# Splitting the q/k band-store semaphores of the projection phase into first-part and second/third-part pairs, with the sync engine's stores reordered to match

A Trainium2 kernel in raw Bass, reviewed for correctness before it was run.

## The reference

~~~python
import numpy as np
import jax
import jax.numpy as jnp
def _softmax(x, axis=-1):
    return jax.nn.softmax(x, axis=axis)
def _gelu(x):
    return jax.nn.gelu(x, approximate=True)
def _silu(x):
    return jax.nn.silu(x)
def _sigmoid(x):
    return jax.nn.sigmoid(x)
def _layernorm(x, axis=-1, eps=1e-05):
    m = jnp.mean(x, axis=axis, keepdims=True)
    v = jnp.var(x, axis=axis, keepdims=True)
    return (x - m) / jnp.sqrt(v + eps)
def _scatter_add(tgt, idx, src, axis=0):
    return tgt.at[idx].add(src)
def _segment_sum(src, seg, n):
    return jax.ops.segment_sum(src, seg, n)
kernel_name = 'mk_metaformer_d1_conv_nhwc768_r4_23c597'
def setup_inputs(seed: int=0):
    np.random.seed(seed)
    _w = jnp.asarray
    def _rec_inputs():
        import jax
        import jax.numpy as jnp
        _gk = jax.random.key(seed)
        x = -0.0005058 + 1 * jax.random.normal(jax.random.fold_in(_gk, 1), (2, 48, 48, 192), jnp.float32)
        return x
    x = _rec_inputs()
    def _L0_conv_setup():
        import jax, jax.numpy as jnp
        import numpy as np
        D_MODEL = 192
        D_HEAD = 16
        N_HEADS = D_MODEL // D_HEAD
        KERNEL = 7
        NEG_INF = -1e+30
        def make_neighbourhood_mask(kernel_h, kernel_w, canvas_h, canvas_w):
            h_ramp = jnp.arange(canvas_h)
            w_ramp = jnp.arange(canvas_w)
            h_pos, w_pos = jnp.meshgrid(h_ramp, w_ramp, indexing='ij')
            start_h = jnp.clip(h_pos - kernel_h // 2, 0, canvas_h - kernel_h)[..., None, None]
            end_h = start_h + kernel_h
            start_w = jnp.clip(w_pos - kernel_w // 2, 0, canvas_w - kernel_w)[..., None, None]
            end_w = start_w + kernel_w
            h_range = h_ramp.reshape(1, 1, canvas_h, 1)
            w_range = w_ramp.reshape(1, 1, 1, canvas_w)
            mask = (h_range >= start_h) & (h_range < end_h) & (w_range >= start_w) & (w_range < end_w)
            return mask.reshape(canvas_h * canvas_w, canvas_h * canvas_w)
        key = jax.random.key(seed)
        k1, k2, k3, k4, k5, k6 = jax.random.split(key, 6)
        x = jax.random.normal(k1, (2, 48, 48, D_MODEL), dtype=jnp.float32)
        registers = jax.random.normal(k2, (16, D_MODEL), dtype=jnp.float32)
        scale = 1.0 / np.sqrt(D_MODEL)
        qkv_w = jax.random.normal(k3, (3 * D_MODEL, D_MODEL), dtype=jnp.float32) * scale
        qkv_b = jax.random.normal(k4, (3 * D_MODEL,), dtype=jnp.float32) * 0.01
        out_w = jax.random.normal(k5, (D_MODEL, D_MODEL), dtype=jnp.float32) * scale
        out_b = jax.random.normal(k6, (D_MODEL,), dtype=jnp.float32) * 0.01
        return {'x': x, 'registers': registers, 'qkv_w': qkv_w, 'qkv_b': qkv_b, 'out_w': out_w, 'out_b': out_b}
    _L0_conv_all = _L0_conv_setup()
    _L0_conv_in = {k: v for k, v in _L0_conv_all.items() if k in ('registers', 'qkv_w', 'qkv_b', 'out_w', 'out_b')}
    del _L0_conv_all
    def _L0_ffn_setup():
        import jax, jax.numpy as jnp
        import numpy as np
        DIM = 192
        MOE_INTER = 512
        N_EXPERTS = 16
        TOP_K = 2
        SHARED_INTER = 2 * 512
        ROUTE_SCALE = 1.0
        B, S = (8, 49)
        key = jax.random.key(seed)
        ks = jax.random.split(key, 8)
        sc = 0.02
        return {'x': jax.random.normal(ks[0], (B, S, DIM), jnp.float32), 'gate_w': jax.random.normal(ks[1], (N_EXPERTS, DIM), jnp.float32) * sc, 'w1': jax.random.normal(ks[2], (N_EXPERTS, MOE_INTER, DIM), jnp.float32) * sc, 'w2': jax.random.normal(ks[3], (N_EXPERTS, DIM, MOE_INTER), jnp.float32) * sc, 'w3': jax.random.normal(ks[4], (N_EXPERTS, MOE_INTER, DIM), jnp.float32) * sc, 'sw1': jax.random.normal(ks[5], (SHARED_INTER, DIM), jnp.float32) * sc, 'sw2': jax.random.normal(ks[6], (DIM, SHARED_INTER), jnp.float32) * sc, 'sw3': jax.random.normal(ks[7], (SHARED_INTER, DIM), jnp.float32) * sc}
    _L0_ffn_all = _L0_ffn_setup()
    _L0_ffn_in = {k: v for k, v in _L0_ffn_all.items() if k in ('gate_w', 'w1', 'w2', 'w3', 'sw1', 'sw2', 'sw3')}
    del _L0_ffn_all
    return {'x': x, 'L0_conv_registers': _L0_conv_in['registers'], 'L0_conv_qkv_w': _L0_conv_in['qkv_w'], 'L0_conv_qkv_b': _L0_conv_in['qkv_b'], 'L0_conv_out_w': _L0_conv_in['out_w'], 'L0_conv_out_b': _L0_conv_in['out_b'], 'L0_ffn_gate_w': _L0_ffn_in['gate_w'], 'L0_ffn_w1': _L0_ffn_in['w1'], 'L0_ffn_w2': _L0_ffn_in['w2'], 'L0_ffn_w3': _L0_ffn_in['w3'], 'L0_ffn_sw1': _L0_ffn_in['sw1'], 'L0_ffn_sw2': _L0_ffn_in['sw2'], 'L0_ffn_sw3': _L0_ffn_in['sw3']}
def reference(x, L0_conv_registers, L0_conv_qkv_w, L0_conv_qkv_b, L0_conv_out_w, L0_conv_out_b, L0_ffn_gate_w, L0_ffn_w1, L0_ffn_w2, L0_ffn_w3, L0_ffn_sw1, L0_ffn_sw2, L0_ffn_sw3):
    import jax
    import jax.numpy as jnp
    def _L0_conv_ref(x, registers, qkv_w, qkv_b, out_w, out_b):
        import jax, jax.numpy as jnp
        import numpy as np
        D_MODEL = 192
        D_HEAD = 16
        N_HEADS = D_MODEL // D_HEAD
        KERNEL = 7
        NEG_INF = -1e+30
        def make_neighbourhood_mask(kernel_h, kernel_w, canvas_h, canvas_w):
            h_ramp = jnp.arange(canvas_h)
            w_ramp = jnp.arange(canvas_w)
            h_pos, w_pos = jnp.meshgrid(h_ramp, w_ramp, indexing='ij')
            start_h = jnp.clip(h_pos - kernel_h // 2, 0, canvas_h - kernel_h)[..., None, None]
            end_h = start_h + kernel_h
            start_w = jnp.clip(w_pos - kernel_w // 2, 0, canvas_w - kernel_w)[..., None, None]
            end_w = start_w + kernel_w
            h_range = h_ramp.reshape(1, 1, canvas_h, 1)
            w_range = w_ramp.reshape(1, 1, 1, canvas_w)
            mask = (h_range >= start_h) & (h_range < end_h) & (w_range >= start_w) & (w_range < end_w)
            return mask.reshape(canvas_h * canvas_w, canvas_h * canvas_w)
        n, h, w, _ = x.shape
        nh, e = (N_HEADS, D_HEAD)
        s = h * w
        r = registers.shape[0]
        qkv = x @ qkv_w.T + qkv_b
        qkv = qkv.reshape(n, h, w, 3, nh, e)
        qkv = qkv.transpose(3, 0, 4, 1, 2, 5).reshape(3, n, nh, s, e)
        q, k, v = (qkv[0], qkv[1], qkv[2])
        reg_kv = registers @ qkv_w[D_MODEL:].T + qkv_b[D_MODEL:]
        reg_kv = reg_kv.reshape(r, 2, nh, e).transpose(1, 2, 0, 3)
        reg_k = jnp.broadcast_to(reg_kv[0][None], (n, nh, r, e))
        reg_v = jnp.broadcast_to(reg_kv[1][None], (n, nh, r, e))
        k_cat = jnp.concatenate([k, reg_k], axis=-2)
        v_cat = jnp.concatenate([v, reg_v], axis=-2)
        mask = make_neighbourhood_mask(KERNEL, KERNEL, h, w)
        mask_cat = jnp.concatenate([mask, jnp.ones((s, r), dtype=bool)], axis=-1)
        scale = 1.0 / jnp.sqrt(jnp.asarray(e, dtype=x.dtype))
        scores = jnp.einsum('bnqe,bnke->bnqk', q, k_cat) * scale
        scores = jnp.where(mask_cat[None, None], scores, NEG_INF)
        attn = jax.nn.softmax(scores, axis=-1)
        o = jnp.einsum('bnqk,bnke->bnqe', attn, v_cat)
        o = o.transpose(0, 2, 1, 3).reshape(n, h, w, nh * e)
        return o @ out_w.T + out_b
    def _L0_ffn_ref(x, gate_w, w1, w2, w3, sw1, sw2, sw3):
        import jax, jax.numpy as jnp
        import numpy as np
        DIM = 192
        MOE_INTER = 512
        N_EXPERTS = 16
        TOP_K = 2
        SHARED_INTER = 2 * 512
        ROUTE_SCALE = 1.0
        B, S = (8, 49)
        Bb, Ss, D = x.shape
        xf = x.reshape(-1, D)
        T = xf.shape[0]
        scores = jax.nn.softmax(xf @ gate_w.T, axis=-1)
        topw, topi = jax.lax.top_k(scores, TOP_K)
        topw = topw * ROUTE_SCALE
        comb = jnp.zeros((T, N_EXPERTS), xf.dtype).at[jnp.arange(T)[:, None], topi].set(topw)
        h = jax.nn.silu(jnp.einsum('td,eid->tei', xf, w1)) * jnp.einsum('td,eid->tei', xf, w3)
        h = h * comb[:, :, None]
        y = jnp.einsum('tei,edi->td', h, w2)
        z = jax.nn.silu(xf @ sw1.T) * (xf @ sw3.T) @ sw2.T
        return (y + z).reshape(Bb, Ss, D)
    def _gn(v, G=32, eps=1e-05):
        B_, H_, W_, C_ = v.shape
        g = v.reshape(B_, H_, W_, G, C_ // G)
        m = jnp.mean(g, axis=(1, 2, 4), keepdims=True)
        s = jnp.var(g, axis=(1, 2, 4), keepdims=True)
        return ((g - m) / jnp.sqrt(s + eps)).reshape(v.shape)
    def _ln_c(v, eps=1e-06):
        m = jnp.mean(v, axis=-1, keepdims=True)
        s = jnp.var(v, axis=-1, keepdims=True)
        return (v - m) / jnp.sqrt(s + eps)
    def _ln_t(v, eps=1e-05):
        m = jnp.mean(v, axis=-1, keepdims=True)
        s = jnp.var(v, axis=-1, keepdims=True)
        return (v - m) / jnp.sqrt(s + eps)
    def _to_tokens(v):
        B_, H_, W_, C_ = v.shape
        return v.reshape(B_, H_ * W_, C_)
    def _from_tokens(t, like):
        return t.reshape(like.shape)
    x = x + _L0_conv_ref(_ln_c(x), L0_conv_registers, L0_conv_qkv_w, L0_conv_qkv_b, L0_conv_out_w, L0_conv_out_b)
    t = _to_tokens(x)
    t = t + _L0_ffn_ref(_ln_t(t), L0_ffn_gate_w, L0_ffn_w1, L0_ffn_w2, L0_ffn_w3, L0_ffn_sw1, L0_ffn_sw2, L0_ffn_sw3)
    x = _from_tokens(t, x)
    return x
_drawn_inputs = setup_inputs
def setup_inputs(seed=0):
    import zlib
    import numpy as np
    out = dict(_drawn_inputs(seed))
    spreads = {}
    factors = {'L0_conv_qkv_b': 5.792,
     'L0_conv_out_b': 5.43,
     'L0_ffn_gate_w': 8.0,
     'L0_ffn_w1': 8.0,
     'L0_ffn_w2': 8.0,
     'L0_ffn_w3': 8.0,
     'L0_ffn_sw1': 8.0,
     'L0_ffn_sw2': 8.0,
     'L0_ffn_sw3': 8.0}
    for name, (base, spread) in spreads.items():
        noise = np.random.default_rng([zlib.crc32(name.encode()), seed]).standard_normal(out[name].shape)
        drawn = base * np.exp(spread * noise) if base else spread * noise
        out[name] = jnp.asarray(drawn.astype(out[name].dtype))
    for name, factor in factors.items():
        out[name] = (out[name] * factor).astype(out[name].dtype)
    return out
~~~

## The kernel before

This version passed the check below.

Parts that the change does not touch are left out, as marked.

~~~python
import itertools
import concourse.bass as bass
from concourse import mybir
from contextlib import ExitStack
def metaformer_block(nc, x, kv_reg_t, wqk, bqk, wv, bv, wo, bo, gate_t, w13a, w13b, w2, sw13, sw2,
                     ident, tri, mask_q, mask_k, token_ids, iota_e, iota_s, list_init, out):
    f32, bf16, i32 = mybir.dt.float32, mybir.dt.bfloat16, mybir.dt.int32
    ALU, ACT, AX = mybir.AluOpType, mybir.ActivationFunctionType, mybir.AxisListType
    ds = bass.ds
    D, SIDE, NB = 192, 48, 12
    BAND = 8 * SIDE
    T = NB * BAND
    NT = T // 128
    QR, QC, HALO = 8, 16, 3
    KR, KC = QR + 2 * HALO, QC + 2 * HALO
    NREG, H, E = 16, 12, 16
    NKEY = KR * KC
    CH = 110
    KW = 3 * CH
    PADT = HALO * SIDE
    KC0 = [min(max(QC * c - HALO, 0), SIDE - KC) for c in range(3)]
    KC_STEP = KC0[1]
    assert KC0 == [0, KC_STEP, 2 * KC_STEP]
    HD, HG = 16, 6
    WR = QR * KC
    Q_PART, K_PART = (0, 0, 0, 1, 1, 2), (0, 1, 2, 0, 1, 0)
    EX, INTER = 16, 512
    SINTER = 1024
    SLOTS = 2 * T // 128 + EX
    V4 = 4
    XW = 256
    ctx = ExitStack()
    with ctx:
        def sem(name):
            return ctx.enter_context(nc.semaphore(name))
        def sems(name, n):
            return [sem(f"{name}{i}") for i in range(n)]
        q_dram = nc.dram_tensor("q_dram", (3, 2, 96, NT, 128), bf16).ap()
        k_dram = nc.dram_tensor("k_dram", (3, 2, 96, 3, (T // SIDE + 2 * HALO) * KC), bf16).ap()
        kreg_dram = nc.dram_tensor("kreg_dram", (3, 2, 96, NREG), bf16).ap()
        v_dram = nc.dram_tensor("v_dram", (T + 2 * PADT, D), f32).ap()
        xn_dram = nc.dram_tensor("xn_dram", (T + 128, XW), f32).ap()
        xt_dram = nc.dram_tensor("xt_dram", (96, 2, T), f32).ap()
        acc_dram = nc.dram_tensor("acc_dram", (T + 128, D), f32).ap()
        list_dram = nc.dram_tensor("list_dram", (128 * SLOTS, 2), i32).ap()
        top = nc.sbuf_usable_end // 64 * 64 - 128
        cursor = [(nc.sbuf_base + 63) // 64 * 64]
        def place(name, shape, dt, at=None):
            size = 2 if dt == bf16 else 4
            for n in shape[1:]:
                size *= n
            size = (size + 31) // 32 * 32
            where = cursor[0] if at is None else at[0]
            t = nc.alloc_sbuf_tensor_at(name, shape, dt, offset=where)
            if at is None:
                cursor[0] += size
            else:
                at[0] += size
            return t
# ... lines 60 to 84 left out
        a_kr = place("a_kr", [96, 2, 3, 2, WR], f32, at)
        a_qs = place("a_qs", [96, 2, 3, 2, 3, 128], bf16, at)
        a_ks = place("a_ks", [96, 2, 3, 3, 2, WR], bf16, at)
        o_raw = place("o_raw", [128, 3 * 128], f32, at)
        reg_kf = place("reg_kf", [96, 2, NREG], f32, at)
# ... lines 90 to 162 left out
        xb1 = place("xb1", [128, 2, 128], f32, at)
        xb3 = place("xb3", [128, 2, 128], f32, at)
        m_sg = place("m_sg", [128, 2, INTER], f32, at)
        m_h = place("m_h", [128, 2, INTER], f32, at)
        m_hT = place("m_hT", [128, 2, INTER], f32, at)
        ys = place("ys", [128, V4, D], f32, at)
        gidx = place("gidx", [128, V4, 1], i32, at)
        assert at[0] <= nc.sbuf_usable_end
        ps = ctx.enter_context(nc.psum_tensor("ps", [128, 8, 512], f32))
        s_const = sem("s_const")
        s_zero = sem("s_zero")
        s_pad = sem("s_pad")
        s_regin = sem("s_regin")
        r_ps = sem("r_ps")
        r_k = sem("r_k")
        r_kst = sem("r_kst")
        s_bq = sem("s_bq")
        s_ksp = sem("s_ksp")
        r_v = sem("r_v")
        r_vout = sem("r_vout")
        r_vin = sem("r_vin")
        s_kpad = sem("s_kpad")
        a_xld = sems("a_xld", 2)
        a_var = sem("a_var")
        a_pow = sem("a_pow")
        b_var = sem("b_var")
        b_pow = sem("b_pow")
        s_half = sem("s_half")
        s_oz = sem("s_oz")
        a_norm = sem("a_norm")
        a_xTps = sem("a_xTps")
        a_xnTev = sem("a_xnTev")
        a_qps = sems("a_qps", 2)
        a_qev = sems("a_qev", 2)
        a_kps = sems("a_kps", 2)
        a_kev = sems("a_kev", 2)
        a_q1, a_q2, a_q3, a_qres = (sem(f"a_{n}") for n in ("q1", "q2", "q3", "qres"))
        a_k1, a_k2, a_k3, a_kres = (sem(f"a_{n}") for n in ("k1", "k2", "k3", "kres"))
        a_qkst = sems("a_qkst", 2)
        a_vps = sems("a_vps", 2)
        a_vev = sems("a_vev", 2)
        a_vst = sems("a_vst", 2)
        dve_s = sem("dve_s")
        b_qld = sems("b_qld", 3)
        b_kld = sems("b_kld", 3)
        b_xld = sems("b_xld", 3)
        b_xb = sem("b_xb")
        b_vld = sems("b_vld", 3)
        b_S = sems("b_S", 2)
        b_O = sems("b_O", 2)
        b_nm = sem("b_nm")
        b_exp = sems("b_exp", 2)
        b_T = sems("b_T", 2)
        b_TevD = sem("b_TevD")
        b_TevA = sem("b_TevA")
        b_rsum = sem("b_rsum")
        b_R = sem("b_R")
        b_oraw = sem("b_oraw")
        b_oTev = sem("b_oTev")
        b_Pps = sem("b_Pps")
        b_x2 = sem("b_x2")
        b_xn2 = sem("b_xn2")
        b_xTevD = sem("b_xTevD")
        b_xTevA = sem("b_xTevA")
        b_lg = sem("b_lg")
        b_x2st = sems("b_x2st", 3)
        b_xn2st = sems("b_xn2st", 3)
        b_xTst = sems("b_xTst", 3)
        r_sub = sem("r_sub")
        r_exp = sem("r_exp")
        r_m = sem("r_m")
        r_tot = sem("r_tot")
        r_totc = sem("r_totc")
        r_rank = sem("r_rank")
        r_done = sem("r_done")
        l_init = sem("l_init")
        l_cp = sem("l_cp")
# ... lines 240 to 275 left out
            h = 2 * p + hh
            return h // 4, 32 * (h % 4)
        def back(i, c):
            return (i, c - 1) if c else (i - 1, 2)
        def back2(i, c):
            return (i, 0) if c == 2 else (i - 1, c + 1)
        def pair_back(i, c, p, k):
            if p >= k:
                return i, c, p - k
            return None if type(i) is int and i + c == 0 else (*back(i, c), p - k + 6)
        def tails(i, c):
            return min(3 * i + c, 2) if type(i) is int else 2
        def turns(eng, n, body, last=None, apart=1):
            for j in range(apart):
                body(j)
            with eng.Fori(apart, n - 1 if last else n) as j:
                body(j)
            if last:
                last(n - 1)
        def upto(n):
            return max(n + 1, 0) if type(n) is int else n + 1
        def one_back(u, j):
            return 1 - u, j + u - 1
        def windows(a):
            rows = a.rearrange("p g (r c) -> p (g r) c", c=SIDE)
            return [rows[:, :, KC0[c]:KC0[c] + KC] for c in range(3)]
        block = ctx.enter_context(nc.Block())
        @block.sync
        def _(sp):
            for dst, src in ((wqk_sb, wqk), (bqk_sb, bqk), (wv_sb, wv), (bv_sb, bv), (wo_sb, wo), (bo_sb, bo),
                             (gate_sb, gate_t), (ident_sb, ident), (tri_sb, tri.bitcast(bf16)),
                             (ids_sb, token_ids), (iotae_sb, iota_e), (iotas_sb, iota_s), (reg_t, kv_reg_t)):
                sp.dma_start(dst[:], src).then_inc(s_const, 16)
            sp.dma_start(list_dram.rearrange("(p s) w -> p (s w)", p=128), list_init).then_inc(l_init, 16)
            def load_band(n, u, j):
                sp.wait_ge(a_norm, upto(n - 2))
                sp.dma_start(a_x[:, u, :, :], x[ds(n * BAND, BAND), :].rearrange(
                    "(s p) d -> p s d", p=128)).then_inc(a_xld[u], 16)
            def store_parts(n, u):
                for s in range(3):
                    sp.wait_ge((a_q1, a_q2, a_q3)[s], n + 1)
                    sp.dma_start(q_dram[s, :, :, ds(3 * n, 3), :].rearrange("g p c x -> p g (c x)"),
                                 a_qs[:, u, s, :, :, :].rearrange("p g c x -> p g (c x)")).then_inc(a_qkst[u], 16)
                    sp.wait_ge((a_k1, a_k2, a_k3)[s], n + 1)
                    for g in range(2):
                        sp.dma_start(k_dram[s, g, :, :, ds(WR * n + HALO * KC, WR)],
                                     a_ks[:, u, s, :, g, :]).then_inc(a_qkst[u], 16)
            sp.dma_start(qsp[96:120, :, :, :].rearrange("p c h x -> p (c h) x"),
                         mask_q.bitcast(bf16).unsqueeze(1).broadcast_to([24, 3 * H, 128])).then_inc(s_ksp, 16)
            load_band(0, 0, 0)
            load_band(1, 1, 0)
            sp.wait_ge(r_k, 1)
            sp.dma_start(kreg_dram.rearrange("s g p x -> p (s g) x"),
                         reg_ks[:, :, :, :].rearrange("p s g x -> p (s g) x")).then_inc(r_kst, 16)
            sp.wait_ge(r_kst, 16)
            for c in range(3):
                for b in range(6):
                    sp.dma_start(ksp[HD * b:HD * (b + 1), c, :, NKEY:NKEY + NREG],
                                 kreg_dram[K_PART[b]].rearrange("g (h d) x -> d (g h) x", d=HD)
                                 ).then_inc(s_ksp, 16)
            def bands(j):
                for u in range(2):
                    load_band(2 * j + u, u, j)
                    if not u:
                        store_parts(2 * j - 3, 1)
                    else:
                        store_parts(2 * j - 2, 0)
            sp.wait_ge(s_zero, 1)
            sp.dma_start(v_dram[0:PADT, :].rearrange("(p a) d -> p (a d)", a=2),
                         zeros[0:PADT // 2, :]).then_inc(s_pad, 16)
            sp.dma_start(v_dram[PADT + T:2 * PADT + T, :].rearrange("(p a) d -> p (a d)", a=2),
                         zeros[0:PADT // 2, :]).then_inc(s_pad, 16)
            sp.dma_start(xn_dram[T:T + 128, :], zeros[:, 0:XW]).then_inc(s_pad, 16)
            sp.dma_start(acc_dram[T:T + 128, :], zeros[:, 0:D]).then_inc(s_pad, 16)
            sp.wait_ge(r_v, 1)
            sp.wait_ge(s_kpad, 2)
            for c in range(3):
                sp.dma_start(vst[NKEY - 2 * CH:NKEY - 2 * CH + NREG, c, 2, :], reg_v[:, :]).then_inc(r_vin, 16)
            for side in range(2):
                at0 = (WR * NB + HALO * KC) * side
                for s, g in itertools.product(range(3), range(2)):
                    sp.dma_start(k_dram[s, g, :, :, at0:at0 + HALO * KC],
                                 zeros[0:96, 0:3 * HALO * KC // 2].bitcast(bf16).rearrange(
                                     "p (c x) -> p c x", c=3)).then_inc(s_pad, 16)
            load_band(2, 0, 1)
            load_band(3, 1, 1)
            store_parts(0, 0)
            with sp.Fori(2, NB // 2) as j:
                bands(j)
            def tile_in(i, c):
                sp.wait_ge(b_S[1], 3 * upto(3 * i + c - 3))
                sp.dma_start(ksp[96:120, c, :, :], mask_k[:, ds((i * 3 + c) * KW, KW)].bitcast(bf16).unsqueeze(
                    1).broadcast_to([24, H, KW])).then_inc(b_kld[c], 16)
                for b in range(6):
                    sp.dma_start(ksp[HD * b:HD * (b + 1), c, :, 0:NKEY],
                                 k_dram[K_PART[b], :, :, c, ds(WR * i, NKEY)].rearrange(
                                     "g (h d) x -> d (g h) x", d=HD)).then_inc(b_kld[c], 16)
                sp.wait_ge(b_xb, upto(3 * i + c - 3))
                sp.dma_start(x_p[:, c, :], patch(x, i, c, D)).then_inc(b_xld[c], 16)
                sp.wait_ge(b_O[1], 3 * upto(3 * i + c - 3))
                keys = v_dram[ds(i * BAND, KR * SIDE), :].rearrange("(r c) d -> r c d", c=SIDE)
                for k in range(3):
                    rows = min(5, KR - 5 * k)
                    sp.dma_start(vst[0:rows * KC, c, k, :],
                                 keys[5 * k:5 * k + rows, KC0[c]:KC0[c] + KC, :]).then_inc(b_vld[c], 16)
            def tile_out(i, c):
                m = 3 * i + c
                sp.wait_ge(b_x2, m + 1)
                sp.dma_start(patch(acc_dram, i, c, D), x2[:, c, :]).then_inc(b_x2st[c], 16)
                sp.wait_ge(b_xn2, 2 * m + 2)
                sp.dma_start(patch(xn_dram, i, c, XW), xn2[:, c, :]).then_inc(b_xn2st[c], 16)
                sp.wait_ge(b_xTevD, m + 1)
                sp.wait_ge(b_xTevA, m + 1)
                sp.dma_start(xt_dram[:, :, ds(m * 128, 128)], xn2T[:, c, :, :]).then_inc(b_xTst[c], 16)
            sp.wait_ge(r_vin, 48)
            sp.wait_ge(s_pad, 16 * 16)
            for u in range(2):
                sp.wait_ge(a_vst[u], 16)
                sp.wait_ge(a_qkst[u], 144)
            for c in range(3):
                tile_in(0, c)
                n = NB - 3 + c
                store_parts(n, n % 2)
            for u in range(2):
                sp.wait_ge(a_vst[u], 16 * NB // 2)
                sp.wait_ge(a_qkst[u], 144 * NB // 2)
            sp.wait_ge(b_S[0], 1)
            sp.dma_start(sw13_sb[:], sw13).then_inc(c_w, 16)
            sp.dma_start(sw2_sb[:], sw2).then_inc(c_w, 16)
            with sp.Fori(1, NB) as i:
                for c in range(3):
                    tile_in(i, c)
                    tile_out(i - 1, c)
            for c in range(3):
                tile_out(NB - 1, c)
            sp.wait_ge(b_lg, NT)
            for c in range(3):
                sp.wait_ge(b_x2st[c], 16 * NB)
                sp.wait_ge(b_xn2st[c], 16 * NB)
                sp.wait_ge(b_xTst[c], 16 * NB)
            def c_rest(n, u, j, w13, w_2):
                sp.wait_ge(c_acc, 48 * n)
                for s in range(3):
                    sp.dma_start(c_x2[:, s, :], patch(acc_dram, n, s, D)).then_inc(c_x2ld, 16)
                if w13:
                    sp.dma_start(w13a_sb[:, ds(2 * n, 2), :, :], w13a[:, ds(2 * n, 2), :, :]).then_inc(d_w, 16)
                    sp.dma_start(w13b_sb[:, ds(2 * n, 2), :], w13b[:, ds(2 * n, 2), :]).then_inc(d_w, 16)
                if w_2:
                    sp.dma_start(w2_sb[:, ds(2 * n - NW, 2), :, :],
                                 w2[:, ds(2 * n - NW, 2), :, :]).then_inc(d_w, 16)
                for s in range(3):
                    w = 3 * u + s
                    sp.wait_ge(c_z[w % 2], 3 * j + w // 2 + 1)
                    sp.dma_start(patch(acc_dram, n, s, D), c_x2[:, s, :]).then_inc(c_acc, 16)
            sp.dma_start(c_x[:, 0, :, :], xt_dram[:, :, 0:BAND]).then_inc(c_xld[0], 16)
            sp.dma_start(c_x[:, 1, :, :], xt_dram[:, :, BAND:2 * BAND]).then_inc(c_xld[1], 16)
            def c_step(j, w13, w_2, more=True):
                for u in range(2):
                    n = 2 * j + u
                    c_rest(n, u, j, w13, w_2)
                    if more:
                        sp.dma_start(c_x[:, u, :, :],
                                     xt_dram[:, :, ds((n + 2) * BAND, BAND)]).then_inc(c_xld[u], 16)
            NW = 2 * (NB - EX // 2)
            c_step(0, True, False)
            c_step(1, True, False)
            sp.wait_ge(r_done, 1)
            with sp.Fori(2, 4) as j:
                c_step(j, True, True)
            c_step(4, False, True)
            c_step(5, False, True, False)
            for v in range(V4):
                sp.wait_ge(d_sc[v], 16 * SLOTS // V4)
            sp.dma_start(out, acc_dram[0:T, :]).then_inc(s_out, 16)
            sp.wait_ge(s_out, 16)
        @block.gpsimd
        def _(pool):
            nc.gpsimd.memset(zeros[:], 0.0).then_inc(s_zero, 1)
            nc.gpsimd.memset(vst[:, :, 2, :], 0.0).then_inc(s_kpad, 1)
            nc.gpsimd.memset(ksp[0:96, :, :, NKEY + NREG:].rearrange("p c h x -> p (c h) x"), 0.0).then_inc(s_kpad, 1)
            nc.gpsimd.memset(minus_half[:], -0.5).then_inc(s_half, 1)
            pool.wait_ge(s_half, 1)
            def load_q(i, c):
                pool.wait_ge(b_S[1], 3 * upto(3 * i + c - 3))
                for b in range(6):
                    pool.dma_start(qsp[HD * b:HD * (b + 1), c, :, :],
                                   q_dram[Q_PART[b], :, :, ds(3 * i + c, 1), :].rearrange(
                                       "g (h d) n x -> d (g h) (n x)", d=HD)).then_inc(b_qld[c], 16)
            def store_v(j, last=False):
                for u in range(2):
                    if not (last and u):
                        root_a(2 * j + u + 1)
                    pool.wait_ge(a_vev[0], 3 * j + 2 + u)
                    pool.wait_ge(a_vev[1], 3 * j + 1 + 2 * u)
                    pool.dma_start(v_dram[ds(PADT + (2 * j + u) * BAND, BAND), :].rearrange(
                        "(s p) d -> p s d", p=128), a_v[:, u, :, :]).then_inc(a_vst[u], 16)
                    if type(j) is not int or j or u:
                        second_q(*one_back(u, j))
                    if last:
                        if u == 0:
                            pool.wait_ge(a_qkst[0], 144)
                        load_q(0, u)
            def second_q(u, j):
                pool.wait_ge(a_qres, 2 * j + u + 1)
                pool.wait_ge(a_qkst[u], 144 * j)
                pool.sem_inc(passed_pool, 1)
                nc.gpsimd.tensor_copy(a_qs[:, u, 1, :, :, :].rearrange("p c g x -> p (c g x)"),
                                      a_qr[:, u, :, :, :].rearrange("p c g x -> p (c g x)")).then_inc(a_q2, 1)
            def root_a(n):
                pool.wait_ge(a_var, n + 1)
                nc.gpsimd.tensor_tensor(a_rs[:, :], a_ve[:, :], minus_half[:, :], ALU.pow).then_inc(a_pow, 1)
            root_a(0)
            turns(pool, NB // 2, store_v, lambda j: store_v(j, True), apart=2)
            second_q(1, NB // 2 - 1)
            pool.wait_ge(s_const, 16 * 13)
            def root(i, c):
                pool.wait_ge(b_var, 3 * i + c + 1)
                nc.gpsimd.tensor_tensor(b_rs[:, :], b_ve[:, :], minus_half[:, 0:1], ALU.pow).then_inc(b_pow, 1)
            def stage_tile(i, c):
                pool.wait_ge(b_xld[c], 16 * i + 16)
                pool.wait_ge(b_x2, upto(3 * i + c - 3))
                nc.gpsimd.tensor_tensor(xb[:, c, :], x_p[:, c, :], bo_sb[:, :], ALU.add).then_inc(b_xb, 1)
            load_q(0, 2)
            for u in range(2):
                pool.wait_ge(a_qkst[u], 144 * NB // 2)
            for c in range(3):
                stage_tile(0, c)
            root(0, 0)
            with pool.Fori(1, NB) as i:
                for c in range(3):
                    load_q(i, c)
                    stage_tile(i, c)
                    root(*back2(i, c))
            root(NB - 1, 1)
            root(NB - 1, 2)
            pool.wait_ge(r_done, 1)
            pool.wait_ge(l_init, 16)
            def scatter(j):
                for u in range(2):
                    n = 2 * j + u
                    pool.wait_ge(l_sc[u], 32 * j)
                    nc.gpsimd.tensor_copy(idx_stage[:, u, :], pair_idx[:, ds(n, 1), :].squeeze(1)).then_inc(l_cp, 1)
                    nc.gpsimd.tensor_copy(pair_stage[:, u, :, :].rearrange("p a b -> p (a b)"),
                                          pair_val[:, ds(n, 1), :, :].rearrange("p n a b -> p (n a b)")
                                          ).then_inc(l_cp, 1)
                    pool.wait_ge(l_cp, 2 * n + 2)
                    pool.sem_inc(passed_pool, 1)
                    for k in range(2):
                        nc.gpsimd.indirect_dma_start(
                            list_dram, bass.IndirectOffsetOnAxis(ap=idx_stage[:, u, k:k + 1], axis=0),
                            pair_stage[:, u, k, :], None).then_inc(l_sc[u], 16)
            turns(pool, NT // 2, scatter)
            for u in range(2):
                pool.wait_ge(l_sc[u], 32 * NT // 2)
            pool.dma_start(lists[:, :, :].rearrange("p s w -> p (s w)"),
                           list_dram.rearrange("(p s) w -> p (s w)", p=128)).then_inc(l_back, 16)
            pool.wait_ge(l_back, 16)
            for r in range(2):
                pool.wait_ge(c_z[r], 3 * NB // 2)
            pool.wait_ge(c_acc, 48 * NB)
            nc.gpsimd.memset(xb1[64:128, :, :], 0.0).then_inc(d_half, 1)
            pool.wait_ge(d_half, 1)
            nc.gpsimd.memset(xb3[0:64, :, :], 0.0).then_inc(d_half, 1)
# ... lines 539 to 541 left out
                nc.gpsimd.tensor_copy(gidx[:, v, :], lists[:, ds(j, 1), 0]).then_inc(d_ix, 1)
                pool.wait_ge(d_ix, j + 1)
                pool.wait_ge(d_xTps[v % 2], 2 * g + v // 2)
                pool.sem_inc(passed_pool, 1)
                nc.gpsimd.indirect_dma_start(xg[:, v, :], None, xn_dram, bass.IndirectOffsetOnAxis(
                    ap=gidx[:, v, 0:1], axis=0)).then_inc(d_g[v], 16)
            def add_rows(j, v, g, first=False):
                pool.wait_ge(d_y, j + 1)
                if not first:
                    pool.wait_ge(d_sc[(v - 1) % V4], 16 * (g if v == 0 else g + 1))
                pool.sem_inc(passed_pool, 1)
                nc.gpsimd.indirect_dma_start(acc_dram, bass.IndirectOffsetOnAxis(
                    ap=gidx[:, v, 0:1], axis=0), ys[:, v, :], None, compute_op=ALU.add).then_inc(d_sc[v], 16)
            gather(0, 0, 0)
            gather(1, 1, 0)
            def d_step(g, first, last):
                for v in range(V4):
                    j = V4 * g + v
                    if not (last and v >= V4 - 2):
                        gather(j + 2, (v + 2) % V4, g + (v + 2) // V4)
                    if v:
                        add_rows(j - 1, v - 1, g, first and v == 1)
                    elif not first:
                        add_rows(j - 1, V4 - 1, g - 1)
            d_step(0, True, False)
            with pool.Fori(1, SLOTS // V4 - 1) as g:
                d_step(g, False, False)
            d_step(SLOTS // V4 - 1, False, True)
            add_rows(SLOTS - 1, V4 - 1, SLOTS // V4 - 1)
        @block.scalar
        def _(act):
            act.wait_ge(s_const, 16 * 13)
            act.wait_ge(s_bq, 1)
            def xnT_out(u, j):
                act.wait_ge(a_xTps, 2 * j + u + 1)
                nc.scalar.copy(a_xnT[:, u, :, :], ps[0:96, 0:2, 0:BAND]).then_inc(a_xnTev, 1)
            def second_k(u, j):
                act.wait_ge(a_kres, 2 * j + u + 1)
                nc.scalar.copy(a_ks[:, u, 1, :, :, :].rearrange("p c g x -> p (c g x)"),
                               a_kr[:, u, :, :, :].rearrange("p c g x -> p (c g x)")).then_inc(a_k2, 1)
            def qk_out(j, last=False):
                for u in range(2):
                    act.wait_ge(a_qres, upto(2 * j + u - 2))
                    act.wait_ge(a_kres, upto(2 * j + u - 2))
                    for g in range(2):
                        act.wait_ge(a_qps[g], 2 * j + u + 1)
                        nc.scalar.activation(a_qf[:, u, g, :], ps[0:96, 2 + g, 0:BAND], ACT.Identity,
                                             bias=bq_scaled[:, g:g + 1], scale=0.25).then_inc(a_qev[g], 1)
                        if g == 1:
                            if not (last and u):
                                xnT_out(1 - u, j + u)
                        act.wait_ge(a_kps[g], 2 * j + u + 1)
                        nc.scalar.activation(a_kf[:, u, g, :], ps[0:96, 4 + g, 0:BAND], ACT.Identity,
                                             bias=bqk_sb[:, 2 + g:3 + g]).then_inc(a_kev[g], 1)
                    if type(j) is not int or j or u:
                        second_k(*one_back(u, j))
                    act.wait_ge(a_qkst[u], 144 * j)
                    for g in range(2):
                        act.wait_ge(a_qev[g], 2 * j + u + 1)
                        act.wait_ge(a_kev[g], 2 * j + u + 1)
                    for c in range(3):
                        q = a_qf[:, u, :, :].rearrange("p g (r c) -> p g r c", c=SIDE)[:, :, :, QC * c:QC * (c + 1)]
                        ins = nc.scalar.copy(a_qs[:, u, 0, :, c, :].rearrange("p g (r c) -> p g r c", c=QC), q)
                    ins.then_inc(a_q1, 1)
                    for c in range(3):
                        ins = nc.scalar.copy(a_ks[:, u, 0, c, :, :].rearrange("p g (r c) -> p (g r) c", c=KC),
                                             windows(a_kf[:, u, :, :])[c])
                    ins.then_inc(a_k1, 1)
            xnT_out(0, 0)
            turns(act, NB // 2, qk_out, lambda j: qk_out(j, True), apart=2)
            second_k(1, NB // 2 - 1)
            def probsT_odd(i, c, p):
                n = 3 * i + c
                act.wait_ge(b_T[1], 6 * n + p + 1)
                if p == 0 and tails(i, c) > 1:
                    tail_xT(*back2(i, c))
                if type(n) is not int or n or p > 1:
                    act.wait_ge(b_O[p % 2], 3 * n + p // 2)
                nc.scalar.copy(probsT[0:CH, p % 2, 1, :], ps[0:CH, 5, 0:3 * 128]).then_inc(b_TevA, 1)
            def b_tile(i, c):
                n = 3 * i + c
                for p in range(6):
                    act.wait_ge(b_nm, 6 * n + p + 1)
                    for hh in range(2):
                        ins = nc.scalar.activation(probs[:, p % 2, hh, :], ps[:, 2 * (p % 2) + hh, 0:KW], ACT.Exp,
                                                   bias=nmax[:, p % 2, hh:hh + 1],
                                                   accum_out=sums[:, c, 2 * p + hh:2 * p + hh + 1])
                    ins.then_inc(b_exp[p % 2], 1)
                    if p == 2 and tails(i, c):
                        tail_oraw(*back(i, c))
                    if pair_back(i, c, p, 1):
                        probsT_odd(*pair_back(i, c, p, 1))
            def tail_oraw(i, c):
                act.wait_ge(b_O[1], 3 * (3 * i + c) + 3)
                act.wait_ge(b_oTev, 3 * i + c)
# ... lines 637 to 667 left out
            def d_step(g, last):
                for v in range(V4):
# ... lines 670 to 672 left out
                    nc.scalar.activation(m_sg[:, v % 2, :], ps[:, v % 2, :], ACT.Silu).then_inc(d_silu[v % 2], 1)
                    if not (last and v == V4 - 1):
                        xT_split((v + 1) % V4, g + (v + 1) // V4)
            turns(act, NB, silus)
# ... lines 677 to 679 left out
        def _(dve):
# ... lines 681 to 700 left out
            REG_STEPS = 4
            A_STEPS = 2
# ... lines 703 to 720 left out
            def first_left(u, j):
                dve.wait_ge(a_q1, 2 * j + u + 1)
                for c in range(3):
                    q = a_qf[:, u, :, :].rearrange("p g (r c) -> p g r c", c=SIDE)[:, :, :, QC * c:QC * (c + 1)]
                    ins = nc.vector.tensor_tensor(a_qr[:, u, :, c, :].rearrange("p g (r c) -> p g r c", c=QC), q,
                                                  a_qs[:, u, 0, :, c, :].rearrange("p g (r c) -> p g r c", c=QC),
                                                  ALU.subtract)
                ins.then_inc(a_qres, 1)
                dve.wait_ge(a_k1, 2 * j + u + 1)
                for c in range(3):
                    ins = nc.vector.tensor_tensor(a_kr[:, u, c, :, :].rearrange("p g (r c) -> p (g r) c", c=KC),
                                                  windows(a_kf[:, u, :, :])[c],
                                                  a_ks[:, u, 0, c, :, :].rearrange("p g (r c) -> p (g r) c", c=KC),
                                                  ALU.subtract)
                ins.then_inc(a_kres, 1)
            def third(u, j):
                for left, parts, second, made in ((a_qr, a_qs, a_q2, a_q3), (a_kr, a_ks, a_k2, a_k3)):
                    dve.wait_ge(second, 2 * j + u + 1)
                    nc.vector.tensor_tensor(*(a.rearrange("p c g x -> p (c g x)") for a in (
                        parts[:, u, 2, :, :, :], left[:, u, :, :, :], parts[:, u, 1, :, :, :])),
                        ALU.subtract).then_inc(made, 1)
            def v_out(j, last=False):
                for u in range(2):
                    n = 2 * j + u
                    before = type(j) is not int or j or u
                    def v_add(s):
                        w = 3 * u + s
# ... lines 748 to 752 left out
                    v_add(1)
                    if not (last and u):
                        stats(n + 1, 1 - u, j + u)
                        normalize(n + 1, 1 - u, j + u)
                    if type(j) is not int or j:
                        third(u, j - 1)
                    if before:
# ... lines 760 to 770 left out
            B_STEPS = 3
            def probsT_even(i, c, p):
# ... lines 773 to 776 left out
                if p == 2 and tails(i, c) > 1:
                    tail_logits(n - 2)
                if type(n) is not int or n or p > 1:
                    dve.wait_ge(b_O[p % 2], 3 * n + p // 2)
                nc.vector.tensor_copy(probsT[0:CH, p % 2, 0, :], ps[0:CH, 4, 0:3 * 128]).then_inc(b_TevD, 1)
# ... lines 782 to 963 left out
            def d_step(g, first):
                for v in range(V4):
                    q = 2 * g + v // 2
                    pv, pg = ((v - 1), g) if v else (V4 - 1, g - 1)
                    if not (first and v == 0):
                        hT_out(pv, pg)
                    dve.wait_ge(d_silu[v % 2], q + 1)
                    dve.wait_ge(d_b[v % 2], q + 1)
                    dve.wait_ge(d_hTps[v % 2], q)
                    nc.vector.tensor_tensor(m_h[:, v % 2, :], m_sg[:, v % 2, :], ps[:, 2 + v % 2, :],
                                            ALU.mult).then_inc(d_h[v % 2], 1)
                    if not (first and v == 0):
                        y_out(V4 * g + v - 1, pv, pg)
            d_step(0, True)
# ... lines 978 to 983 left out
        def _(pe):
# ... lines 985 to 1003 left out
            def qkv(j, last=False):
                for u in range(2):
# ... lines 1006 to 1016 left out
                    for g in range(4):
                        if g == 3 and not (last and u):
                            transpose_x(n + 1, 1 - u, j + u)
                        made, used, bank = ((a_qps, a_qev, 2), (a_kps, a_kev, 4))[g % 2]
# ... lines 1021 to 1197 left out
            def d_step(g, first, last):
                for v in range(V4):
                    j = V4 * g + v
                    q = 2 * g + v // 2
                    pv, pg = ((v - 1), g) if v else (V4 - 1, g - 1)
                    e = pe.value_load(slot_expert[0:1, ds(j, 1)], min_val=0, max_val=EX - 1)
                    wa = w13a_sb[:].rearrange("p e k d -> p (e k d)")
                    wb = w13b_sb[:].rearrange("p e d -> p (e d)")
                    pe.wait_ge(d_xTev[v % 2], 3 * q + 3)
                    for k, (half, used, made) in enumerate(((xb1, d_silu, d_a), (xb3, d_h, d_b))):
# ... lines 1208 to 1212 left out
                        if k == 0:
                            if not (last and v == V4 - 1):
                                x_T((v + 1) % V4, g + (v + 1) // V4)
                            if not (first and v == 0):
                                h_T(pv, pg)
                    if not (first and v == 0):
                        y_mm(j - 1, pv, pg)
            x_T(0, 0)
# ... lines 1221 to 1226 left out
def _lay_out(x, L0_conv_registers, L0_conv_qkv_w, L0_conv_qkv_b, L0_conv_out_w, L0_conv_out_b,
# ... lines 1228 to 1233 left out
    D, H = 192, 12
# ... lines 1235 to 1287 left out
def kernel(**inputs):
# ... lines 1289 to 1293 left out
    for name, a in _lay_out(**inputs).items():
        arrays[f"in_{name}"] = a
        args.append(nc.dram_tensor(f"in_{name}", a.shape, _mybir.dt.from_np(a.dtype), kind="ExternalInput").ap())
    out = nc.dram_tensor("out", (4608, 192), _mybir.dt.float32, kind="ExternalOutput").ap()
# ... lines 1298 to 1301 left out
~~~

## The change

The projection phase splits each band's q and k into three bf16 parts and stores them to DRAM. One semaphore per band slot used to count all nine stores, so the ScalarE's write of a new first part waited for the older band's second and third parts as well. The change counts first-part stores on `a_st1` and the other two on `a_st23`, lets SP store the first part of band n-2 and the later parts of band n-4 beside the load of band n, and gives the ScalarE's write of a new first part a wait on only the stores that read its own bytes. The aim is to take the second and third parts off the critical path between bands.

~~~diff
--- before.py
+++ after.py
@@ -197,9 +197,10 @@
         a_kps = sems("a_kps", 2)
         a_kev = sems("a_kev", 2)
         a_q1, a_q2, a_q3, a_qres = (sem(f"a_{n}") for n in ("q1", "q2", "q3", "qres"))
         a_k1, a_k2, a_k3, a_kres = (sem(f"a_{n}") for n in ("k1", "k2", "k3", "kres"))
-        a_qkst = sems("a_qkst", 2)
+        a_st1 = sems("a_st1", 2)
+        a_st23 = sems("a_st23", 2)
         a_vps = sems("a_vps", 2)
         a_vev = sems("a_vev", 2)
         a_vst = sems("a_vst", 2)
         dve_s = sem("dve_s")
@@ -310,17 +311,17 @@
             def load_band(n, u, j):
                 sp.wait_ge(a_norm, upto(n - 2))
                 sp.dma_start(a_x[:, u, :, :], x[ds(n * BAND, BAND), :].rearrange(
                     "(s p) d -> p s d", p=128)).then_inc(a_xld[u], 16)
-            def store_parts(n, u):
-                for s in range(3):
+            def store_parts(n, u, parts, stored):
+                for s in parts:
                     sp.wait_ge((a_q1, a_q2, a_q3)[s], n + 1)
                     sp.dma_start(q_dram[s, :, :, ds(3 * n, 3), :].rearrange("g p c x -> p g (c x)"),
-                                 a_qs[:, u, s, :, :, :].rearrange("p g c x -> p g (c x)")).then_inc(a_qkst[u], 16)
+                                 a_qs[:, u, s, :, :, :].rearrange("p g c x -> p g (c x)")).then_inc(stored[u], 16)
                     sp.wait_ge((a_k1, a_k2, a_k3)[s], n + 1)
                     for g in range(2):
                         sp.dma_start(k_dram[s, g, :, :, ds(WR * n + HALO * KC, WR)],
-                                     a_ks[:, u, s, :, g, :]).then_inc(a_qkst[u], 16)
+                                     a_ks[:, u, s, :, g, :]).then_inc(stored[u], 16)
             sp.dma_start(qsp[96:120, :, :, :].rearrange("p c h x -> p (c h) x"),
                          mask_q.bitcast(bf16).unsqueeze(1).broadcast_to([24, 3 * H, 128])).then_inc(s_ksp, 16)
             load_band(0, 0, 0)
             load_band(1, 1, 0)
@@ -332,15 +333,17 @@
                 for b in range(6):
                     sp.dma_start(ksp[HD * b:HD * (b + 1), c, :, NKEY:NKEY + NREG],
                                  kreg_dram[K_PART[b]].rearrange("g (h d) x -> d (g h) x", d=HD)
                                  ).then_inc(s_ksp, 16)
+            def store_1(n, u):
+                store_parts(n, u, (0,), a_st1)
+            def store_23(n, u):
+                store_parts(n, u, (1, 2), a_st23)
             def bands(j):
                 for u in range(2):
                     load_band(2 * j + u, u, j)
-                    if not u:
-                        store_parts(2 * j - 3, 1)
-                    else:
-                        store_parts(2 * j - 2, 0)
+                    store_23(2 * j + u - 4, u)
+                    store_1(2 * j + u - 2, u)
             sp.wait_ge(s_zero, 1)
             sp.dma_start(v_dram[0:PADT, :].rearrange("(p a) d -> p (a d)", a=2),
                          zeros[0:PADT // 2, :]).then_inc(s_pad, 16)
             sp.dma_start(v_dram[PADT + T:2 * PADT + T, :].rearrange("(p a) d -> p (a d)", a=2),
@@ -358,9 +361,10 @@
                                  zeros[0:96, 0:3 * HALO * KC // 2].bitcast(bf16).rearrange(
                                      "p (c x) -> p c x", c=3)).then_inc(s_pad, 16)
             load_band(2, 0, 1)
             load_band(3, 1, 1)
-            store_parts(0, 0)
+            store_1(0, 0)
+            store_1(1, 1)
             with sp.Fori(2, NB // 2) as j:
                 bands(j)
             def tile_in(i, c):
                 sp.wait_ge(b_S[1], 3 * upto(3 * i + c - 3))
@@ -390,16 +394,23 @@
             sp.wait_ge(r_vin, 48)
             sp.wait_ge(s_pad, 16 * 16)
             for u in range(2):
                 sp.wait_ge(a_vst[u], 16)
-                sp.wait_ge(a_qkst[u], 144)
-            for c in range(3):
-                tile_in(0, c)
-                n = NB - 3 + c
-                store_parts(n, n % 2)
+                sp.wait_ge(a_st1[u], 48)
+                sp.wait_ge(a_st23[u], 96)
+            store_23(NB - 4, 0)
+            tile_in(0, 0)
+            store_1(NB - 2, 0)
+            store_23(NB - 3, 1)
+            tile_in(0, 1)
+            store_1(NB - 1, 1)
+            store_23(NB - 2, 0)
+            tile_in(0, 2)
+            store_23(NB - 1, 1)
             for u in range(2):
                 sp.wait_ge(a_vst[u], 16 * NB // 2)
-                sp.wait_ge(a_qkst[u], 144 * NB // 2)
+                sp.wait_ge(a_st1[u], 48 * NB // 2)
+                sp.wait_ge(a_st23[u], 96 * NB // 2)
             sp.wait_ge(b_S[0], 1)
             sp.dma_start(sw13_sb[:], sw13).then_inc(c_w, 16)
             sp.dma_start(sw2_sb[:], sw2).then_inc(c_w, 16)
             with sp.Fori(1, NB) as i:
@@ -472,13 +483,14 @@
                     if type(j) is not int or j or u:
                         second_q(*one_back(u, j))
                     if last:
                         if u == 0:
-                            pool.wait_ge(a_qkst[0], 144)
+                            pool.wait_ge(a_st1[0], 48)
+                            pool.wait_ge(a_st23[0], 96)
                         load_q(0, u)
             def second_q(u, j):
                 pool.wait_ge(a_qres, 2 * j + u + 1)
-                pool.wait_ge(a_qkst[u], 144 * j)
+                pool.wait_ge(a_st23[u], 96 * j)
                 pool.sem_inc(passed_pool, 1)
                 nc.gpsimd.tensor_copy(a_qs[:, u, 1, :, :, :].rearrange("p c g x -> p (c g x)"),
                                       a_qr[:, u, :, :, :].rearrange("p c g x -> p (c g x)")).then_inc(a_q2, 1)
             def root_a(n):
@@ -496,9 +508,10 @@
                 pool.wait_ge(b_x2, upto(3 * i + c - 3))
                 nc.gpsimd.tensor_tensor(xb[:, c, :], x_p[:, c, :], bo_sb[:, :], ALU.add).then_inc(b_xb, 1)
             load_q(0, 2)
             for u in range(2):
-                pool.wait_ge(a_qkst[u], 144 * NB // 2)
+                pool.wait_ge(a_st1[u], 48 * NB // 2)
+                pool.wait_ge(a_st23[u], 96 * NB // 2)
             for c in range(3):
                 stage_tile(0, c)
             root(0, 0)
             with pool.Fori(1, NB) as i:
@@ -576,8 +589,9 @@
                 act.wait_ge(a_xTps, 2 * j + u + 1)
                 nc.scalar.copy(a_xnT[:, u, :, :], ps[0:96, 0:2, 0:BAND]).then_inc(a_xnTev, 1)
             def second_k(u, j):
                 act.wait_ge(a_kres, 2 * j + u + 1)
+                act.wait_ge(a_st23[u], 96 * j)
                 nc.scalar.copy(a_ks[:, u, 1, :, :, :].rearrange("p c g x -> p (c g x)"),
                                a_kr[:, u, :, :, :].rearrange("p c g x -> p (c g x)")).then_inc(a_k2, 1)
             def qk_out(j, last=False):
                 for u in range(2):
@@ -594,9 +608,9 @@
                         nc.scalar.activation(a_kf[:, u, g, :], ps[0:96, 4 + g, 0:BAND], ACT.Identity,
                                              bias=bqk_sb[:, 2 + g:3 + g]).then_inc(a_kev[g], 1)
                     if type(j) is not int or j or u:
                         second_k(*one_back(u, j))
-                    act.wait_ge(a_qkst[u], 144 * j)
+                    act.wait_ge(a_st1[u], 48 * j)
                     for g in range(2):
                         act.wait_ge(a_qev[g], 2 * j + u + 1)
                         act.wait_ge(a_kev[g], 2 * j + u + 1)
                     for c in range(3):
~~~

## The check

The check is the build for the chip, then a run in the instruction-level simulator with its race detector on. The run must end, and the outputs must be finite and agree with the reference within bounds. The ways it can end:

A. it passes
B. a data race: two accesses to the same memory (SBUF, PSUM or DRAM) that nothing orders, a PSUM bank conflict among them
C. a semaphore race: a wait that different increments can meet, or an increment or clear that is not ordered with a wait and can change what the wait sees
D. deadlock or hang: instructions wait on each other for ever, whether the build finds the cycle, the simulator stops, or the run times out
E. NaN or inf turns up in an output or on the way
F. wrong values: finite, but they differ from the reference by more than the check allows
G. a read of memory that was never written or still holds another tile's data, or an access out of bounds
H. the build refuses the kernel: no space, an operand or instruction that the hardware rules do not allow, or a check of the builder such as low-precision accumulation
I. the chip stops the program with an error

## The review, before the run

**Counts.** `store_1` issues three DMAs (48) and `store_23` six (96).
- `store_1` covers bands 0 and 1, then 2j-2 and 2j-1 for j=2..5 (2..9), then 10 and 11.
- `store_23` covers 2j-4 and 2j-3 for j=2..5 (0..7), then 8, 9, 10, 11.
- Each slot therefore gets six bands, so `48 * NB // 2` = 288 and `96 * NB // 2` = 576 are exact on SP and Pool.

**Part 0 reuse.** ScalarE rewrites `a_qs[:, u, 0]` and `a_ks[:, u, 0]` for band n after `act.wait_ge(a_st1[u], 48 * j)`, so band n-2 is stored. The other reader, `first_left(n-2)`, is covered by the `a_qres` and `a_kres` waits at the top of `qk_out`.

**Part 1 reuse.** Pool's `second_q` waits `a_st23[u]` at 96j. `second_k` used to lean on the earlier all-parts wait; the change adds `act.wait_ge(a_st23[u], 96 * j)`. `third(n-2)` also reads part 1, but its results had to exist before those stores were issued.

**Part 2 reuse.** `third(n)` waits `a_q2` and `a_k2`, whose producers have already waited for `a_st23`.

**New overlap.** Part 0 may now be written while parts 1 and 2 of the same slot are being read. The parts are contiguous blocks, 1536 bytes for q and 2112 for k per partition, so no bytes are shared. The DRAM sides differ in `s`.

**Left-over buffers.** `first_left(n)` overwrites `a_qr[u]` and `a_kr[u]`, which `third(n-2)` read. The full-store wait used to order these; `a_st1` does not. The order survives. In `v_out(n)`, `third(n-2)` is traced before the hidden block that should hold `first_left(n-1)`. That sets `a_kres`, which `second_k(n-1)` awaits before part 0 of band n raises `a_q1`, and `first_left(n)` waits for `a_q1`. Pool's and ScalarE's reads are covered by `third`'s waits.

**Semaphore ambiguity.** Band n+2's first `a_st23` store needs `a_q2`, which Pool raises only after seeing all 96 of band n. Band n+2's `a_st1` stores need `a_q1`, raised after ScalarE's wait. Increments of two bands in one slot cannot mix below a threshold.

The q part-1 store of band n may raise `a_st23` before ScalarE reaches its wait in `second_k(n)`. Every earlier increment has landed by then, so the wait cannot be met early. The old Pool wait on `a_qkst` had the same relation to the part-0 stores.

**Deadlock.** At SP index n the order is load n (`a_norm` ≥ n-1), `store_23(n-4)`, `store_1(n-2)`.
- `second_k(n-1)`, in `qk_out(n)`, needs `store_23(n-3)` at SP index n+1. That needs load n+1 (band n-1 normalized), part 0 of band n-2, and `third(n-3)` from `v_out(n-1)`. None depends on `qk_out(n)`.
- Start: `store_1(1)` needs `qk_out(1)`, hence bands 2's load, already issued; its store waits are for zero. `store_23(0)` needs `third(0)` in `v_out(2)`, which needs load 3, also issued.
- Tail: `second_k(10)` needs `store_23(8)`; `second_k(11)` and `second_q(11)` need `store_23(9)`. Both precede `store_23(10)` and `store_23(11)`. The `tile_in(0, c)` waits are all zero.

**DRAM reads.** `tile_in(0, c)` reads k of bands 0 and 1; SP waits 48 and 96 on both slots. `load_q(0, c)` reads band 0 only; Pool waits on slot 0 for both semaphores. Later tiles follow the full waits.

**Build and numerics.** There are two more semaphores; the visible list stays below the 256 on the core, of which some are reserved. Shapes and arithmetic are unchanged. Expressions such as `2 * j + u - 4` start at zero. A leftover `a_qkst` in omitted code would stop the build, but none is visible.

**Least trust:** the ScalarE wait on `a_st23` in `second_k`, together with the now indirect ordering of `third` before `first_left`.

Chances: A 84%, B 5%, C 4%, D 3%, E 0.5%, F 1%, G 0.5%, H 1.5%, I 0.5%.

Forecast: A.

## The result

The version passed the check.

## Why

The pass agrees with the counts and orders that the printed code gives. No run with a single wait left out is shown, so the slips below are reasoned from the code and not run.

**Part 1 of k.** Before the change, ScalarE's only store wait in this path was `act.wait_ge(a_qkst[u], 144 * j)` ahead of the part-0 copies. Because it covered all nine stores of band n-2, it also protected the later write of `a_ks[:, u, 1]` in `second_k`. Its replacement, `act.wait_ge(a_st1[u], 48 * j)`, covers part 0 only. The added line `act.wait_ge(a_st23[u], 96 * j)` in `second_k` restores the lost cover. Without it, ScalarE could overwrite part 1 of k while band n-2's store still reads it, which would be a data race.

**Parts 1 and 2 elsewhere.** Pool's `pool.wait_ge(a_st23[u], 96 * j)` protects part 1 of q. Part 2 is written by `third`, which waits on `a_q2` and `a_k2`. Both are raised only after their producers have waited for 96j.

**What the counts mean.** `store_1` adds 48 per band and `store_23` adds 96. Each slot gets six bands, so the totals are 288 and 576, as in `48 * NB // 2` and `96 * NB // 2`.

The skill page "DMA: Bandwidth & Descriptors" warns that a shared count can be filled by a later DMA. Here it cannot. The next band's part-0 stores need `a_q1`, raised after ScalarE's `a_st1` wait. Its later-part stores need `a_q2` first, raised after Pool saw all 96. With one common semaphore, part-0 stores of band n could run beside later-part stores of band n-2, and a threshold would no longer say which had landed.

**Left-over buffers.** `first_left(n)` overwrites `a_qr` and `a_kr`, which `third(n-2)` reads. The old full-store wait ordered the two. Now the order goes through VectorE's program order, `a_kres`, `second_k(n-1)` and `a_q1`. `third(u, j - 1)` is printed ahead of `if before:`, but the call of `first_left` is in omitted lines.

**Progress of SP.** At index n, SP issues load n, then `store_23(n-4)`, then `store_1(n-2)`.
- The later parts of band n-4 need `third(n-4)`, traced in `v_out(n-2)` after the normalization of band n-1. Load n-1 is already issued.
- Part 0 of band n-2 needs `second_k(n-3)` first, hence `store_23(n-5)`, issued at index n-1.

A lag of two for `store_23` would probably deadlock. SP would stand at `store_23(n-2)`, ahead of load n+1 in its order. VectorE's `third(n-2)` stands in `v_out(n)` behind `stats(n + 1, 1 - u, j + u)`. SP would wait for `third`, and VectorE for that load. The body of `stats` is omitted, so its wait on the load is inferred.

In the tail, `store_23(NB - 4, 0)` stands first. Moved behind `store_1(NB - 1, 1)`, it would leave SP waiting for part 0 of band 11. On ScalarE that write follows `second_k(10)`, which would wait for the moved store.

**DRAM reads.** The first tiles read q of band 0 and k of bands 0 and 1. SP's waits for 48 and 96 on both slots, and Pool's on slot 0, cover these. Later tiles follow the full totals.

**Not settled.** The pass does not isolate which wait is necessary, and it shows no time saved. Omitted bodies such as `stats`, `normalize` and the end of `v_out` were not read.

## On a chip

A simulator pass does not show that the earlier part-0 stores save time on a chip, and no chip run is shown. The indirect order of `third` before `first_left` rests on VectorE keeping its queue in order, which the skill page "TensorE: Matmul & The Clock Gate" states as strict FIFO. The thresholds 48j and 96j rest on the code admitting no increment of a later band before they are reached.

## The review in hindsight

The forecast was right. The step that decided it was separating the wait that the change narrowed from everything the old wait had covered by accident. The review noted that "`second_k` used to lean on the earlier all-parts wait" and found the added line that replaces it. It then did the same for `a_qr` and `a_kr`, where no line was added and the order had to be rebuilt through `a_kres` and `a_q1`.

The semaphore section also held: it named what gates the next band's stores on each counter, and it treated the early q part-1 increment openly as harmless because every earlier increment had landed.

The left-over-buffer chain uses a hidden call, which the review marked with "should hold". One link was left unsaid: `a_kres` from `first_left(n-1)` vouches for `third(n-2)`, as far as the printed code shows, because VectorE runs its queue in order. That does not change the conclusion.

The deadlock section showed that the chosen lags work but did not ask which neighbouring lag would fail, so it gives the reader little sense of the margin.

## What to carry to other kernels

When one semaphore is split into narrower ones, list every buffer the old wait covered, including those it covered only because it came earlier on the same engine. For each, find the new wait or the chain that replaces it. Where several DMAs share a counter, check that no increment of the next round can be issued before the threshold of this round is reached. Where the stores are reordered on an issuing engine, walk each store's producer back to the loads and stores it needs and confirm that they stand earlier in that engine's order.
